# Adaptive-norm transformer block with linear attention and table-coded gated FFN

A Trainium2 kernel in raw Bass, and a series of changes to it. Each change is traced through the code, then its result is given.

The kernel handles eight groups of 512 rows in two passes. Pass A normalises a group, modulates it, projects k, v and q in twelve slots, accumulates the key-value sums and stores the q features to DRAM; pass B forms the attention output and the gated FFN. SP issues the loads and stores, PE the matmuls and transposes into PSUM banks, ACT the activations and PSUM reads, DVE the statistics, the table lookups and the scaling, and Pool further elementwise work and the cross-partition maxima. For the projections and the FFN's gate and up products, operands are split into high and low parts, and three products are summed for each. Counting semaphores, some primed with an initial value, order the engines and the reuse of buffers.

## The inputs

The reference program's inputs, by name, type and shape:

~~~text
L0_attn_hidden_states: float32 [2, 2048, 512]
L0_attn_q_w: float32 [512, 512]
L0_attn_q_b: float32 [512]
L0_attn_k_w: float32 [512, 512]
L0_attn_k_b: float32 [512]
L0_attn_v_w: float32 [512, 512]
L0_attn_v_b: float32 [512]
L0_attn_o_w: float32 [512, 512]
L0_attn_o_b: float32 [512]
L0_ffn_lut: float32 [16]
L0_ffn_gate_idx: int32 [1376, 512]
L0_ffn_up_idx: int32 [1376, 512]
L0_ffn_down_idx: int32 [512, 1376]
L0_c: float32 [2, 512]
L0_wmod: float32 [512, 3072]
~~~

## The kernel

This version passes the check below. Parts that the changes do not touch are left out, as marked.

~~~python
from contextlib import ExitStack
import concourse.bass as bass
from concourse import mybir
ALU = mybir.AluOpType
ACT = mybir.ActivationFunctionType
AX = mybir.AxisListType
F32 = mybir.dt.float32
F16 = mybir.dt.float16
U32 = mybir.dt.uint32
I32 = mybir.dt.int32
RMAX = bass.bass_isa.ReduceOp.max
P = 128
BATCHES, SEQ, HID = 2, 2048, 512
HEADS = 16
HEAD = HID // HEADS
INTER = 1376
TABLE = 16
KC = HID // P
GROUP = 512
TILES = GROUP // P
GROUPS = BATCHES * SEQ // GROUP
PER_BATCH = SEQ // GROUP
FC = -(-INTER // P)
TAIL = INTER - (FC - 1) * P
OUTS = 2 * TILES + KC
LN_EPS = 1e-5
ATTN_EPS = 1e-6
EXPONENT, MAGNITUDE = 0x7F800000, 0x7FFFFFFF
PARTS = 3
PIECES = FC * PARTS
LOOK_0, LOOK_PAIR, LOOK_5, LOOK_6, LOOK_7 = 5, 7, 4, 3, 3
LOOK_A = LOOK_0 + 2 * LOOK_PAIR + LOOK_5 + LOOK_6 + LOOK_7
LOOK_B0 = PIECES - LOOK_A
LOOK_STEPS = [
    ("bit", "m1", 2, None, 0), ("bit", "m2", 4, None, 0), ("bit", "m3", 8, None, 0), ("ones", "m0", None, None, 0),
    ("leaf", "b", 1, None, 4), ("leaf", "w", 0, None, 4), ("leaf", "c", 2, None, 4), ("leaf", "d", 3, None, 4),
    ("pick", "w", "m1", "b", 6), ("pick", "c", "m1", "d", 8), ("leaf", "b", 4, None, 9), ("leaf", "d", 5, None, 10),
    ("pick", "w", "m2", "c", 10), ("pick", "b", "m1", "d", 12), ("leaf", "c", 6, None, 13), ("leaf", "d", 7, None, 14),
    ("pick", "c", "m1", "d", 16), ("pick", "b", "m2", "c", 17), ("pick", "w", "m3", "b", 18),
]
LOOK_BUFS = ("m3", "b", "c", "d", "m0", "m1", "m2")
STEPS = len(LOOK_STEPS)
C_MAX, C_AMAX, C_POW, C_INV = 0, 8, 16, 24
S_K, S_V, S_Q, S_H1, S_H2, S_LUT, S_M0, S_M1 = range(8)
C_SPLIT, C_INV_K, C_INV_V, C_INV_Q, C_NEG_Q, C_INV_G, C_HID, C_INV_D, C_INV_O, C_TMP = 32, 33, 34, 35, 36, 37, 38, 39, 40, 42
def adaln_kernel(nc, x, qwT, qb, kwT, kb, vwT, vb, owT, ob, lut, gateT, upT, downT, cT, wmod, out):
    with ExitStack() as ctx:
        def sb(name, shape, dt):
            return ctx.enter_context(nc.sbuf_tensor(name, shape, dt))
        def sem(name):
            return ctx.enter_context(nc.semaphore(name))
# ... lines 52 to 135 left out
        bank = [ctx.enter_context(nc.psum_tensor(f"bank{i}", [P, HID], F32)) for i in range(8)]
        kv_bank = [bank[6 + i][:, 0:2 * (P + 1)].rearrange("p (k n) -> p k n", k=2) for i in range(2)]
        qp_dram = nc.dram_tensor("qp_dram", (GROUPS, P, KC * GROUP), F32, kind="Internal").ap()
        def sems(names):
            return (sem(n) for n in names.split())
# ... lines 141 to 173 left out
        def chunked(w, k=KC):
            return w.rearrange("(k p) n -> p k n", k=k)
        def flat(v):
            return v.rearrange("p k n -> p (k n)")
        def c1(i):
            return sc[:, bass.ds(i, 1)]
        def rows_of(j):
            return P if j < FC - 1 else TAIL
        def last_use(j):
            return j - 1 if j >= 2 else -j
        def wait_apart(eng, s, n):
            eng.wait_ge(s, n)
            eng.sem_inc(waited, 1)
        def run(extra, at):
            for piece in extra.get(at, ()):
                piece()
        XN_SLOT, XT_SLOT, M_LATE = 3, 5, 1
        ROW_BANK, COL_BANK = (4, 5, 0, 1), (7, 0)
        def primed(eng, pairs):
            for s, n in pairs:
                eng.sem_inc(s, n)
        @block.sync
        def _(sp):
# ... lines 197 to 199 left out
            def load_mod(m):
                sp.dma_start(mod_raw[m], chunked(wmod[:, m * HID:(m + 1) * HID])).then_inc(mod_in[m], 16)
            load_mod(1)
            load_mod(0)
            sp.dma_start(xg[:, 0], xv[0]).then_inc(x_in[0], 16)
            sp.dma_start(raw[0], chunked(kwT)).then_inc(raw_in[0], 16)
            load_mod(2)
# ... lines 207 to 211 left out
            load_mod(5)
            sp.dma_start(xg[:, 1], xv[1]).then_inc(x_in[1], 16)
            load_mod(4)
            load_mod(3)
            def load_indices(j, s):
                m = rows_of(j)
                for w, src in ((0, gateT), (1, upT)):
                    sp.dma_start(ffn_idx[:, j, w, :, 0:m], chunked(src[:, j * P:j * P + m])).then_inc(s, 16)
                sp.dma_start(ffn_idx[0:m, j, 2].rearrange("p k n -> p (k n)"), downT[j * P:j * P + m, :]).then_inc(s, 16)
# ... lines 221 to 228 left out
            for j in range(4, FC):
                if j == FC - 1:
                    sp.wait_ge(consts, 2)
                load_indices(j, idx_rest)
            def stage_a(g, par, load):
                if load:
                    sp.wait_ge(xT_done, 4 * g + 4)
                    sp.dma_start(xg[:, par], xv[g + 2]).then_inc(x_in[par], 16)
                sp.wait_ge(qp_done, 4 * g + 8)
                sp.dma_start(qp_dram[g], flat(qp[:])).then_inc(qp_out, 16)
            stage_a(0, 0, True)
            with sp.Fori(0, 2) as pair:
# ... lines 241 to 245 left out
            sp.wait_ge(xT_done, 4 * 6 + 4)
            sp.dma_start(xg[:, 0], xv[0]).then_inc(x_in[0], 16)
            stage_a(6, 0, False)
            sp.wait_ge(proj_done, OUTS * 7 + 2 * OUTS)
            sp.wait_ge(qp_out, 16 + 16)
            sp.dma_start(flat(q0), qp_dram[0]).then_inc(q0_in, 16)
            stage_a(7, 1, False)
            sp.wait_ge(qp_out, 16 * 8 + 16)
            sp.dma_start(flat(qp[:]), qp_dram[1]).then_inc(q_in, 16)
            sp.wait_ge(x2T_done, 8)
            sp.dma_start(xg[:, 1], xv[1]).then_inc(x_in[1], 16)
            def stage_b(g, par, load, last=False):
                if load:
                    sp.wait_ge(qn_f_done, 4 * g + 8)
                    sp.dma_start(flat(qp[:]), qp_dram[g + 2]).then_inc(q_in, 16)
                if last:
                    for t in range(TILES):
                        sp.wait_ge(y_done, 4 * g + 5 + t)
                        sp.dma_start(ov[g][:, t], xg[:, par, t]).then_inc(last_stored, 16)
                    return
                sp.wait_ge(y_done, 4 * g + 8)
                sp.dma_start(ov[g], xg[:, par]).then_inc(stored[par], 16)
                if load:
                    sp.wait_ge(stored[par], 16 * (g // 2 + 1))
                    sp.dma_start(xg[:, par], xv[g + 2]).then_inc(x_in[par], 16)
            stage_b(0, 0, True)
            sp.wait_ge(looked, 4)
# ... lines 273 to 279 left out
            for par in range(2):
                sp.wait_ge(stored[par], 16 * (GROUPS // 2 - par))
            sp.wait_ge(last_stored, 16 * TILES)
        @block.gpsimd
        def _(pool):
            primed(pool, ((h_done, 4), (kp_done, 4), (qp_done, 4), (nmr_done, 2), (qn_done, 4), (h2_done, 4),
                          (nmr2_done, 2), (hid_done, FC), (y_done, 4)))
            step = [0]
            def link(ins):
                step[0] += 1
                ins.then_inc(pool_step, 1)
                pool.wait_ge(pool_step, step[0])
            link(pool.memset(ident[:], 0.0))
# ... lines 293 to 300 left out
            def all_max(n, count):
                pool.wait_ge(maxed, count)
                pool.partition_all_reduce(c1(C_AMAX + n), c1(C_MAX + n), P, RMAX).then_inc(reduced, 1)
                pool.wait_ge(reduced, count)
            def norm(n, ready, s_ve, s_rstd, s_nmr):
                wait_apart(pool, ready, 4 * n + 4)
                pool.tensor_scalar(ve[:], mv[:, :, 1], 1.0, LN_EPS, ALU.mult, ALU.add).then_inc(s_ve, 1)
                pool.wait_ge(s_ve, n + 1)
                pool.tensor_tensor(rstd[:], ve[:], half[:], ALU.pow).then_inc(s_rstd, 1)
                wait_apart(pool, s_rstd, n + 1)
                pool.tensor_scalar(nmr[:], mv[:, :, 0], -1.0, 0.0, ALU.mult, ALU.add).then_inc(s_nmr, 1)
                pool.wait_ge(s_nmr, 2 * n + 3)
                pool.tensor_tensor(nmr[:], nmr[:], rstd[:], ALU.mult).then_inc(s_nmr, 1)
                wait_apart(pool, s_nmr, 2 * n + 4)
            def xn_a(n, par):
                norm(n, stats_done, ve_done, rstd_done, nmr_done)
                for t in range(TILES):
                    pool.tensor_scalar(xg[:, par, t], xg[:, par, t], rstd[:, t:t + 1], nmr[:, t:t + 1],
                                       ALU.mult, ALU.add).then_inc(xn_done, 1)
            def h_lo_a(n, par, c):
                pool.wait_ge(h_f_done, 4 * n + c + 5)
                pool.tensor_tensor(h[:, par, 1, c], h_f[:, c % 2], h[:, par, 0, c], ALU.subtract).then_inc(h_done, 1)
            def k_bias(g, t):
                pool.wait_ge(k_read, 4 * g + t + 1)
                pool.tensor_tensor(k_t, k_t, kb_row[:], ALU.add).then_inc(k_biased, 1)
            def kp_out(g, t):
                pool.wait_ge(k_act, 4 * g + t + 1)
                pool.tensor_tensor(kp[:, t % 2], k_e, kp[:, t % 2], ALU.add).then_inc(kp_done, 1)
            def qp_sum(g, c):
                pool.wait_ge(q_act, 4 * g + c + 1)
                pool.tensor_tensor(qp[:, c], q_e, qp[:, c], ALU.add).then_inc(qp_done, 1)
            def stage_a(g, par, more, extra={}, late=0):
                for o in range(OUTS):
                    if o < 2 * TILES and o % 2 == 0:
                        k_bias(g, o // 2)
                    if o < 2 * TILES and o % 2 == 1:
                        kp_out(g, o // 2)
                    if more and o == XN_SLOT:
                        xn_a(g + 1, 1 - par)
                    if o >= 2 * TILES:
                        qp_sum(g, o - 2 * TILES)
                    if more and 0 <= o - late - XT_SLOT - 1 < KC:
                        h_lo_a(g + 1, 1 - par, o - late - XT_SLOT - 1)
                    run(extra, o)
            def qn_lo(n, c):
                k = 4 * n + c + 1
                pool.wait_ge(qn_hi_done, k)
                pool.tensor_tensor(qn[:, 1, c], qn_f[:, c % 2], qn[:, 0, c], ALU.subtract).then_inc(qn_done, 1)
            def xob(n, par):
                wait_apart(pool, x_in[par], 64 + 16 * (n // 2 + 1))
                wait_apart(pool, obga_ready, n // PER_BATCH + 1)
                for t in range(TILES):
                    pool.tensor_tensor(xg[:, par, t], xg[:, par, t], obga[:, n // PER_BATCH], ALU.add).then_inc(xob_done, 1)
            def xn_b(n, par, rows):
                norm(n, stats2_done, ve2_done, rstd2_done, nmr2_done)
                wait_apart(pool, x2T_done, 4 * n + 4)
                for t in range(TILES):
                    pool.tensor_scalar(rows[:, t], xg[:, par, t], rstd[:, t:t + 1], nmr[:, t:t + 1],
                                       ALU.mult, ALU.add).then_inc(xn2_done, 1)
            def h_lo_b(n, par, c):
                pool.wait_ge(h2_f_done, 4 * n + c + 5)
                pool.tensor_tensor(h[:, par, 1, c], h_f[:, c % 2], h[:, par, 0, c], ALU.subtract).then_inc(h2_done, 1)
            all_max(S_LUT, 1)
            norm(0, stats_done, ve_done, rstd_done, nmr_done)
# ... lines 365 to 367 left out
            for c in range(KC):
                h_lo_a(0, 0, c)
            pool.wait_ge(h_done, 8)
            all_max(S_Q, 5)
            def h2_max():
                pool.wait_ge(xn_done, 4 * 1 + 4)
                all_max(S_H2, 6)
            def clear_tail():
                pool.wait_ge(cols_done, 2)
                pool.memset(w_ffn[:, (FC - 1) * PARTS * GROUP:PIECES * GROUP], 0).then_inc(consts, 1)
            pool.wait_ge(rows_in, 5 * 16)
            stage_a(0, 0, True, {4: [h2_max, clear_tail]})
            with pool.Fori(0, 2) as pair:
                for par in (1, 0):
                    stage_a(2 * pair + (2 - par), par, True)
            stage_a(5, 1, True)
            def m0_max():
                pool.wait_ge(xn_done, 4 * 7 + 4)
                pool.wait_ge(kp_done, 4 * 6 + 3 + 4)
                pool.wait_ge(k_biased, 4 * 6 + 4)
                all_max(S_M0, 7)
            stage_a(6, 0, True, {6: [m0_max]}, M_LATE)
            stage_a(7, 1, False, {2: [lambda: xob(0, 0)], 5: [lambda: qn_lo(0, 0)], 6: [lambda: qn_lo(0, 1)],
                                  8: [lambda: qn_lo(0, 2)], 9: [lambda: qn_lo(0, 3), lambda: xn_b(0, 0, xg[:, 1])]})
            for c in range(KC):
                h_lo_b(0, 0, c)
            def hid_lo(g, j):
                m, i = rows_of(j), j % 2
                pool.wait_ge(hid_hi_done, FC * g + j + 1)
                pool.tensor_tensor(hid[0:m, i, 1], hid_f[0:m, i], hid[0:m, i, 0], ALU.subtract).then_inc(hid_done, 1)
            def stage_b(g, par, more, load, extra={}):
                n, np = g + 1, 1 - par
                before = {1: [lambda: qn_lo(n, 0)], 2: [lambda: qn_lo(n, 1)], 3: [lambda: qn_lo(n, 2), lambda: xob(n, np)],
# ... lines 401 to 409 left out
                for t in range(TILES):
                    pool.wait_ge(y_read, 4 * g + t + 5)
                    pool.tensor_tensor(xg[:, par, t], xg[:, par, t], y_t[:, t % 2], ALU.add).then_inc(y_done, 1)
            def m1_max():
                pool.wait_ge(h2_done, 4 * 2 + 4 + 1)
                all_max(S_M1, 8)
# ... lines 416 to 423 left out
        def _(act):
# ... lines 425 to 427 left out
            act.activation(silu_c, ct, ACT.Silu).then_inc(silu_done, 1)
            def h_chunk(par, c, h_f_sem, scale, bias):
                act.activation(h[:, par, 0, c], bank[c % 2][:], ACT.Identity, bias=bias, scale=scale)
                act.activation(h_f[:, c % 2], bank[c % 2][:], ACT.Identity, bias=bias, scale=scale).then_inc(h_f_sem, 1)
            def h_a(n, par, c):
                b = n // PER_BATCH
                act.wait_ge(xT_done, 4 * n + c + 1)
                act.wait_ge(h_done, 4 * n + c + 3)
                if c == 0:
                    act.wait_ge(proj_done, OUTS * n + OUTS)
                h_chunk(par, c, h_f_done, modm[:, 0, c, bass.ds(b, 1)], modm[:, 1, c, bass.ds(b, 1)])
            def v_out(g, t):
                act.wait_ge(proj_done, OUTS * g + 2 * t + 2 + 2 * OUTS)
                act.wait_ge(kv_done, 4 * g + t + 3)
                act.activation(v_one[:, t % 2, :, 0:P],
                               bank[2 + (2 * t + 1) % 4][:].rearrange("p (k n) -> p k n", k=KC),
                               ACT.Copy, scale=c1(C_INV_V)).then_inc(v_read, 1)
            def k_out(g, t):
                act.wait_ge(proj_done, OUTS * g + 2 * t + 1 + 2 * OUTS)
                act.wait_ge(k_pos, 4 * g + t + 4)
                act.activation(k_t, bank[2 + 2 * t % 4][:], ACT.Copy, scale=c1(C_INV_K)).then_inc(k_read, 1)
            def k_acts(g, t):
                act.wait_ge(k_biased, 4 * g + t + 1)
                act.wait_ge(kp_done, 4 * g + t + 4)
                act.wait_ge(kv_done, 4 * g + t + 3)
                act.activation(k_e, k_t, ACT.Relu, scale=-1.0).then_inc(k_neg, 1)
                act.activation(kp[:, t % 2], k_t, ACT.Relu).then_inc(k_pos, 1)
                act.wait_ge(k_neg, 4 * g + t + 1)
                act.activation(k_e, k_e, ACT.Exp, scale=-1.0).then_inc(k_act, 1)
            def q_acts(g, c):
                act.wait_ge(proj_done, OUTS * g + 2 * TILES + c + 1 + 2 * OUTS)
                act.wait_ge(qp_done, 4 * g + c + 4)
                if c == 0:
                    act.wait_ge(qp_out, 16 * g + 16)
                src = bank[2 + c]
                act.activation(q_e, src[:], ACT.Relu, bias=qb_neg[:, c:c + 1], scale=c1(C_NEG_Q)).then_inc(q_neg, 1)
                act.activation(qp[:, c], src[:], ACT.Relu, bias=qb_col[:, c:c + 1], scale=c1(C_INV_Q)).then_inc(q_read, 1)
                act.wait_ge(q_neg, 4 * g + c + 1)
                act.activation(q_e, q_e, ACT.Exp, scale=-1.0).then_inc(q_act, 1)
            def stage_a(g, par, more, extra={}, late=0):
                for o in range(OUTS):
                    if o < 2 * TILES and o % 2 == 0:
                        k_out(g, o // 2)
                    if o < 2 * TILES and o % 2 == 1:
                        k_acts(g, o // 2)
                        v_out(g, o // 2)
                    if o >= 2 * TILES:
                        q_acts(g, o - 2 * TILES)
                    if more and 0 <= o - late - XT_SLOT < KC:
                        h_a(g + 1, 1 - par, o - late - XT_SLOT)
                    run(extra, o)
            def qs_all(n, q, s, count):
                act.wait_ge(s, count)
                for c in range(KC):
                    act.activation(q[:, c], q[:, c], ACT.Copy,
                                   scale=ksq[:, bass.ds(n // PER_BATCH, 1), c]).then_inc(qs_done, 1)
            def den(n, c):
                k = 4 * n + c + 1
                act.wait_ge(z_done, k)
                act.wait_ge(qn_done, k + 2)
                act.activation(qn_f[:, c % 2], bank[c % 2][:], ACT.Copy, bias=ATTN_EPS / SEQ).then_inc(z_read, 1)
            def qn_hi(n, c):
                act.wait_ge(qn_f_done, 4 * n + c + 1)
                if c == 0:
                    act.wait_ge(o_done, 4 * n + 4)
                act.activation(qn[:, 0, c], qn_f[:, c % 2], ACT.Copy).then_inc(qn_hi_done, 1)
            def h_b(n, par, c):
                b = n // PER_BATCH
                act.wait_ge(x2T_done, 4 * n + c + 5)
                act.wait_ge(h2_done, 4 * n + c + 3)
                if c == 0:
                    act.wait_ge(up_done, FC * n + FC)
                h_chunk(par, c, h2_f_done, modm[:, 2, c, bass.ds(b, 1)], modm[:, 3, c, bass.ds(b, 1)])
            def row_out(i):
                act.wait_ge(rows_done, i + 1)
                act.activation((ga_row, gb_row)[i // 2][:, i % 2], bank[ROW_BANK[i]][:], ACT.Copy).then_inc(rows_read, 1)
            act.wait_ge(nmr_done, 4)
            for t in range(TILES):
                act.activation(xg[:, 0, t], xg[:, 0, t], ACT.Identity, bias=nmr[:, t:t + 1],
                               scale=rstd[:, t:t + 1]).then_inc(xn_done, 1)
            act.wait_ge(h1_ready, 1)
            for c in range(KC):
                h_a(0, 0, c)
            row_out(0)
            row_out(1)
            stage_a(0, 0, True, {0: [lambda: act.wait_ge(v_ready, 1)], 2: [lambda: row_out(2)], 3: [lambda: row_out(3)],
                                 6: [lambda: act.wait_ge(q_ready, 1)]})
            with act.Fori(0, 2) as pair:
# ... lines 516 to 525 left out
            def silu_gate(g, j):
                m = rows_of(j)
                act.wait_ge(gate_done, FC * g + j + 1)
                act.wait_ge(hid_f_done, FC * g + FC + last_use(j))
                act.activation(silu_g[0:m, j % 2], bank[6][0:m], ACT.Silu, scale=c1(C_INV_G)[0:m]).then_inc(silu_g_done, 1)
            def hid_hi(g, j):
                m, i = rows_of(j), j % 2
                act.wait_ge(hid_f_done, FC * g + j + 1 + FC)
                act.wait_ge(down_done, FC * g + FC + last_use(j))
                act.activation(hid[0:m, i, 0], hid_f[0:m, i], ACT.Copy).then_inc(hid_hi_done, 1)
            def stage_b(g, par, more, load):
                n, np = g + 1, 1 - par
                before = {0: [lambda: den(n, 0)], 1: [lambda: qn_hi(n, 0), lambda: den(n, 1)],
# ... lines 539 to 559 left out
        def _(dve):
            primed(dve, ((kv_read, 2), (look, STEPS), (hid_f_done, FC), (y_read, 4)))
            step = [0]
            def link(ins):
                step[0] += 1
                ins.then_inc(dve_step, 1)
                dve.wait_ge(dve_step, step[0])
            def pow2(n):
                link(dve.tensor_scalar(c1(C_TMP), c1(C_AMAX + n), 1e-30, None, ALU.max))
                bits = c1(C_TMP).bitcast(U32)
                link(dve.tensor_scalar(c1(C_POW + n).bitcast(U32), bits, EXPONENT, None, ALU.bitwise_and))
                link(dve.tensor_scalar(c1(C_INV + n).bitcast(U32), bits, EXPONENT, EXPONENT,
                                       ALU.bitwise_and, ALU.bitwise_xor))
            def absmax(src, n):
                axis = {1: AX.X, 2: AX.XY, 3: AX.XYZ}[len(src.shape) - 1]
                dve.tensor_reduce(c1(C_MAX + n), src, axis, ALU.max, apply_absolute_value=True).then_inc(maxed, 1)
            def weight(i, n, count, col):
                dve.wait_ge(reduced, count)
                pow2(n)
                link(dve.tensor_scalar(c1(C_SPLIT), c1(C_INV + n), 2.0 ** 13, None, ALU.mult))
                link(dve.tensor_scalar(flat(whi[:, i]), flat(raw[i]), c1(C_SPLIT), None, ALU.mult))
                dve.scalar_tensor_tensor(flat(wlo[:, i]), flat(raw[i]), c1(C_SPLIT), flat(whi[:, i]),
                                         ALU.mult, ALU.subtract).then_inc(w_split, 1)
                if n != S_K:
                    inverse(col, n)
            def inverse(col, n):
                link(dve.scalar_tensor_tensor(c1(col), c1(C_POW + S_H1), 2.0 ** -23, c1(C_POW + n), ALU.mult, ALU.mult))
            def mod_columns(s, n):
                src = bank[COL_BANK[s // 2]][:, 0:2 * KC * BATCHES].rearrange("p (s k b) -> p s k b", s=2, k=KC)
                dve.tensor_scalar(mods[:, s], src[:, 0], 1.0, None, ALU.add)
                link(dve.tensor_scalar(mods[:, s + 1], src[:, 1], 1.0, 0.0, ALU.mult, ALU.add))
                absmax(mods[:, s:s + 2], n)
            def mod_scale(s, n):
                pow2(n)
                link(dve.tensor_scalar(c1(C_SPLIT), c1(C_INV + n), 2.0 ** 8, None, ALU.mult))
                link(dve.tensor_scalar(modm[:, s:s + 2].rearrange("p a b c -> p (a b c)"),
                                       mods[:, s:s + 2].rearrange("p a b c -> p (a b c)"), c1(C_SPLIT), None, ALU.mult))
            def stats_a(n, par):
                dve.wait_ge(x_in[par], 16 * (n // 2 + 1))
                dve.wait_ge(nmr_done, 2 * n + 2)
                for t in range(TILES):
                    dve.bn_stats(stats[:, t], xg[:, par, t]).then_inc(stats_raw, 1)
                for t in range(TILES):
                    wait_apart(dve, stats_raw, 4 * n + t + 1)
                    dve.bn_aggr(mv[:, t], stats[:, t]).then_inc(stats_done, 1)
# ... lines 605 to 642 left out
            def h2_columns():
                dve.wait_ge(cols_done, 2)
                mod_columns(2, S_H2)
# ... lines 646 to 654 left out
            def clamp(row, temps):
                sign, size = (temps[:, i].bitcast(U32) for i in range(2))
                link(dve.tensor_scalar(sign.bitcast(F32), row, 0.0, None, ALU.is_ge))
                link(dve.tensor_scalar(size, row.bitcast(U32), MAGNITUDE, None, ALU.bitwise_and))
                link(dve.tensor_scalar(sign.bitcast(F32), sign.bitcast(F32), 2.0, -1.0, ALU.mult, ALU.add))
                link(dve.scalar_tensor_tensor(row, size.bitcast(F32), 0.25, sign.bitcast(F32), ALU.max, ALU.mult))
            def look_step(p, wide, i, done):
                kind, dst, a, b, need = LOOK_STEPS[i]
                words = w_ffn[:, bass.ds(p * GROUP, GROUP * (2 if wide else 1))]
                def buf(k):
                    if k == "w":
                        return words
                    k = LOOK_BUFS.index(k)
                    return look_wide[k] if wide else look_buf[:, k]
                if done + need:
                    dve.wait_ge(look, done + need)
                if kind == "bit":
                    ins = dve.tensor_scalar(buf(dst), words, a, None, ALU.bitwise_and)
                elif kind == "ones":
                    ins = dve.tensor_scalar(buf(dst).bitcast(I32), words.bitcast(I32), 31, 31,
                                            ALU.logical_shift_left, ALU.arith_shift_right)
                elif kind == "leaf":
                    ins = dve.tensor_scalar(buf(dst), buf("m0"), tab_x[:, a:a + 1], tab[:, 2 * a:2 * a + 1],
                                            ALU.bitwise_and, ALU.bitwise_xor)
                else:
                    ins = dve.copy_predicated(buf(dst), buf(a), buf(b))
                ins.then_inc(look, 1)
            def in_twos(first, pieces):
                return [(first + p, p + 1 < pieces) for p in range(0, pieces, 2)]
            def lookup(units, before, share, shares):
                total = len(units) * STEPS
                if share == 0:
                    dve.wait_ge(look, before)
                    dve.sem_clear(look)
                for i in range(total * share // shares, total * (share + 1) // shares):
                    p, wide = units[i // STEPS]
                    look_step(p, wide, i % STEPS, i // STEPS * STEPS)
            def kv_sum(g):
                dve.wait_ge(kv_done, 4 * g + 8)
                for i in range(2):
                    acc = kv[:, g // PER_BATCH, 2 * i:2 * i + 2]
                    dve.wait_ge(kv_read, 2 * g + i + 1)
                    dve.tensor_tensor(acc, acc, kv_bank[i], ALU.add).then_inc(kv_read, 1)
            def stage_a(g, par, more, look=None, extra={}):
                if more:
                    stats_a(g + 1, 1 - par)
                for o in range(OUTS):
                    run(extra, o)
                    if o == OUTS - 2:
                        kv_sum(g)
                    if look:
                        units, before, share, shares = look
                        lookup(units, before, share + o, shares)
            def m_att(b):
                link(dve.tensor_scalar(ksq[:, b], kv[:, b, :, P], 1.0 / SEQ, None, ALU.mult))
                link(dve.tensor_scalar(krec[:], kv[:, b, :, P], 1e-30, None, ALU.max))
                link(dve.reciprocal(krec[:], krec[:]))
                for c in range(KC):
                    a = kv[:, b, c, 0:P]
                    link(dve.scalar_tensor_tensor(a, a, krec[:, c:c + 1], vb_row[:, c * P:(c + 1) * P], ALU.mult, ALU.add))
                    link(dve.tensor_tensor(a, a, same_head[:], ALU.mult))
                dve.sem_inc(att_done, 1)
            def m_attT(b):
                dve.wait_ge(attT_done, b + 1)
                dve.tensor_copy(att_T[b], bank[0][:].rearrange("p (k n) -> p k n", k=KC)).then_inc(attT_read, 1)
            def m_out(b, c):
                dve.wait_ge(m_done, b * KC + c + 1)
                dve.tensor_tensor(m_full[:, b * KC + c], bank[(c + 1) % 2][:], ga_row[:, b], ALU.mult).then_inc(m_read, 1)
            def m_max(b):
                dve.wait_ge(m_read, b * KC + KC)
                absmax(m_full[:, b * KC:b * KC + KC], S_M0 + b)
            def m_scale(b):
                dve.wait_ge(reduced, 7 + b)
                pow2(S_M0 + b)
                link(dve.tensor_scalar(c1(C_SPLIT), c1(C_INV + S_M0 + b), 2.0 ** 13, None, ALU.mult))
                link(dve.tensor_scalar(c1(C_INV_O + b), c1(C_POW + S_M0 + b), 2.0 ** -29, None, ALU.mult))
            def m_cut(b, c):
                c = b * KC + c
                link(dve.tensor_scalar(m_tmp[b], m_full[:, c], c1(C_SPLIT), None, ALU.mult))
                link(dve.tensor_copy(m_split[:, c, 0], m_tmp[b]))
                link(dve.tensor_tensor(m_split[:, c, 1], m_tmp[b], m_split[:, c, 0], ALU.subtract))
            def o_bias(b):
                link(dve.tensor_tensor(obga[:, b], obga[:, b], ga_row[:, b], ALU.mult))
                dve.sem_inc(obga_ready, 1)
            def qn_full(n, q, c):
                k = 4 * n + c + 1
                dve.wait_ge(z_read, k + 4)
                dve.reciprocal(qn_f[:, c % 2], qn_f[:, c % 2]).then_inc(rec_done, 1)
                dve.wait_ge(rec_done, k)
                dve.scalar_tensor_tensor(qn_f[:, c % 2], q[:, c], 2.0 ** 15, qn_f[:, c % 2],
                                         ALU.mult, ALU.mult).then_inc(qn_f_done, 1)
            def x1_tile(n, par, t):
                k = 4 * n + t + 1
                dve.wait_ge(o_done, k + 4)
                dve.wait_ge(xob_done, k)
                dve.scalar_tensor_tensor(xg[:, par, t], bank[t % 2][:], c1(C_INV_O + n // PER_BATCH), xg[:, par, t],
                                         ALU.mult, ALU.add).then_inc(x1_done, 1)
                dve.wait_ge(x1_done, k)
                if t == 0:
                    dve.wait_ge(nmr2_done, 2 * n + 2)
                dve.bn_stats(stats[:, t], xg[:, par, t]).then_inc(stats2_raw, 1)
                wait_apart(dve, stats2_raw, k)
                dve.bn_aggr(mv[:, t], stats[:, t]).then_inc(stats2_done, 1)
            dve.wait_ge(idx_first, 6 * 16)
            pair_steps = -(-LOOK_PAIR // 2) * STEPS
            stage_a(0, 0, True, (in_twos(0, LOOK_0), STEPS, 0, OUTS), {3: [h2_columns], 5: [h2_scales]})
            steps_0 = -(-LOOK_0 // 2) * STEPS
            dve.wait_ge(look, steps_0)
            dve.sem_inc(look, pair_steps - steps_0)
            dve.wait_ge(idx_rest, (FC - 2) * 3 * 16)
            for pair in range(2):
                units = in_twos(LOOK_PAIR * pair + LOOK_0, LOOK_PAIR)
                for par in (1, 0):
                    stage_a(2 * pair + (2 - par), par, True, (units, pair_steps, (1 - par) * OUTS, 2 * OUTS))
            dve.wait_ge(rows_read, 4)
            stage_a(5, 1, True, (in_twos(LOOK_0 + 2 * LOOK_PAIR, LOOK_5), pair_steps, 0, OUTS),
                    {0: [lambda: clamp(ga_row[:, 0], hid_f)], 6: [lambda: m_att(0)], 11: [lambda: m_attT(0)]})
            dve.wait_ge(look, LOOK_5 // 2 * STEPS)
            dve.sem_inc(looked, 1)
            first_6 = LOOK_A - LOOK_7 - LOOK_6
            stage_a(6, 0, True, ([(first_6 + p, False) for p in range(LOOK_6)], LOOK_5 // 2 * STEPS, 0, OUTS),
                    {3: [lambda: m_out(0, 0), lambda: m_out(0, 1)],
                     4: [lambda: m_out(0, 2), lambda: m_out(0, 3)], 5: [lambda: m_max(0)], 6: [lambda: o_bias(0)],
                     8: [lambda: m_scale(0)], 9: [lambda: m_cut(0, 0)], 10: [lambda: m_cut(0, 1)], 11: [lambda: m_cut(0, 2)]})
            def look_7(*shares):
                for share in shares:
                    lookup([(first_6 + LOOK_6 + p, False) for p in range(LOOK_7)], LOOK_6 * STEPS, share, OUTS)
            stage_a(7, 1, False, extra={
                0: [lambda: m_cut(0, 3), lambda: look_7(0, 1), lambda: dve.sem_inc(m_ready, 1)], 1: [lambda: look_7(2, 3)],
                2: [lambda: qn_full(0, q0, 0)], 4: [lambda: qn_full(0, q0, 1)], 6: [lambda: qn_full(0, q0, 2)],
                8: [lambda: qn_full(0, q0, 3), lambda: look_7(4, 5)],
                9: [lambda: x1_tile(0, 0, 0), lambda: look_7(6), lambda: x1_tile(0, 0, 1), lambda: look_7(7),
                    lambda: x1_tile(0, 0, 2), lambda: x1_tile(0, 0, 3)]})
            look_7(8, 9, 10)
            def hid_full(g, j):
                m, i = rows_of(j), j % 2
                k = FC * g + j + 1
                dve.wait_ge(silu_g_done, k + 1)
                dve.wait_ge(up_done, k + 2 * FC)
                dve.wait_ge(hid_done, FC * g + FC + last_use(j))
                dve.scalar_tensor_tensor(hid_f[0:m, i], bank[7][0:m], c1(C_HID)[0:m], silu_g[0:m, i],
                                         ALU.mult, ALU.mult).then_inc(hid_f_done, 1)
            def y_tile(g, t):
                k = 4 * g + t + 1
                dve.wait_ge(y_done, k + 2)
                dve.scalar_tensor_tensor(y_t[:, t % 2], bank[2 + t][:], c1(C_INV_D), gb_row[:, g // PER_BATCH],
                                         ALU.mult, ALU.mult).then_inc(y_read, 1)
            def look_b(share):
                lookup([(PIECES - LOOK_B0 + p, False) for p in range(LOOK_B0)], LOOK_7 * STEPS, share, FC - 3)
            def stage_b(g, par, more, load, looks=False, extra={}, early={}):
                n, np = g + 1, 1 - par
                before = {5: [lambda: x1_tile(n, np, 1)], 6: [lambda: x1_tile(n, np, 3)]}
                after = {0: [lambda: qn_full(n, qp, 0)], 1: [lambda: qn_full(n, qp, 1)], 2: [lambda: qn_full(n, qp, 2)],
                         3: [lambda: qn_full(n, qp, 3)], 4: [lambda: x1_tile(n, np, 0)], 5: [lambda: x1_tile(n, np, 2)]}
                for j in range(FC):
# ... lines 810 to 816 left out
                    if looks and j < FC - 2:
                        if j:
                            look_b(j - 1)
                        else:
                            look_7(11)
                            dve.wait_ge(look, LOOK_7 * STEPS)
                            dve.sem_inc(looked, 1)
                        if j == 5:
                            dve.wait_ge(look, (LOOK_B0 - PARTS) * STEPS)
                            dve.sem_inc(looked, 1)
                        if j == FC - 3:
                            dve.wait_ge(look, LOOK_B0 * STEPS)
                            dve.sem_inc(looked, 1)
                if more:
# ... lines 831 to 849 left out
        def _(pe):
            primed(pe, ((proj_done, 2 * OUTS), (kv_done, 4), (o_done, 4), (x2T_done, 4), (up_done, 2 * FC), (down_done, FC)))
            def three(dst, pairs, start=True, stop=True):
                last = None
                for i, ((a_hi, a_lo), (b_hi, b_lo)) in enumerate(pairs):
                    first, end = start and i == 0, stop and i == len(pairs) - 1
                    pe.matmul(dst, a_hi, b_hi, start=first, stop=False)
                    pe.matmul(dst, a_hi, b_lo, start=False, stop=False)
                    last = pe.matmul(dst, a_lo, b_hi, start=False, stop=end)
                return last
            def turn(src, c, done):
                for t in range(TILES):
                    last = pe.transpose(bank[c % 2][:, t * P:(t + 1) * P], src[:, t, c * P:(c + 1) * P], ident[:])
                last.then_inc(done, 1)
            def xT_a(n, par, c):
                if c == 0:
                    pe.wait_ge(xn_done, 4 * n + 4)
                pe.wait_ge(h_f_done, 4 * n + c + 3)
                turn(xg[:, par], c, xT_done)
            def out_a(g, par, o):
                if o == 0:
                    pe.wait_ge(h_done, 4 * g + 8)
                if o < 4:
                    pe.wait_ge(q_read, 4 * g + o + 1)
                elif o % 2 == 0:
                    pe.wait_ge(k_read, 4 * g + (o - 4) // 2 + 1)
                else:
                    pe.wait_ge(v_read, 4 * g + (o - 5) // 2 + 1)
# ... lines 878 to 882 left out
                else:
                    c = o - 2 * TILES
                    pairs = [((whi[:, 2, k, c * P:(c + 1) * P], wlo[:, 2, k, c * P:(c + 1) * P]), (hi, lo))
                             for k, (hi, lo) in enumerate(h_chunks)]
                three(bank[2 + o % 4][:], pairs).then_inc(proj_done, 1)
            def kv_a(g, t):
                pe.wait_ge(kp_done, 4 * g + t + 5)
                pe.wait_ge(v_read, 4 * g + t + 1)
                if t == 0:
# ... lines 892 to 897 left out
                last.then_inc(kv_done, 1)
            def stage_a(g, par, more, extra={}, late=0, first=False):
                for o in range(OUTS):
                    if first and o in (0, 1, 2 * TILES):
                        pe.wait_ge(w_split, min(o + 1, 3))
                    out_a(g, par, o)
                    if first and o == 3:
                        pe.wait_ge(maxed, 3)
                    if o in (3, 5, 7, 9):
                        kv_a(g, (o - 3) // 2)
                    if more and 0 <= o - late - XT_SLOT < KC:
                        xT_a(g + 1, 1 - par, o - late - XT_SLOT)
                    run(extra, o)
            def m_turn(b):
                pe.wait_ge(att_done, b + 1)
                if b == 0:
                    pe.wait_ge(h_f_done, 4 * 6 + 3 + 4)
                else:
                    pe.wait_ge(x1_done, 4 * 2 + 3)
# ... lines 917 to 919 left out
            def m_prod(b, c):
                if c == 0:
                    pe.wait_ge(ow_in[b], 16)
                    pe.wait_ge(attT_read, b + 1)
                    if b == 0:
                        pe.wait_ge(h_f_done, 4 * 6 + 4 + 4)
                    else:
                        pe.wait_ge(x1_done, 4 * 2 + 4)
# ... lines 928 to 930 left out
            def z_piece(n, q, c):
                pe.wait_ge(qs_done, 4 * n + c + 1)
                if c < 2:
                    pe.wait_ge(h2_f_done, 4 * n + c + 3)
                else:
                    pe.wait_ge(z_read, 4 * n + c + 3)
                pe.matmul(bank[c % 2][:], same_head[:], q[:, c], start=True, stop=True).then_inc(z_done, 1)
# ... lines 938 to 949 left out
            def t_piece(n, rows, c):
                if c == 0:
                    pe.wait_ge(xn2_done, 4 * n + 4)
                if c < 2:
                    pe.wait_ge(x1_done, 4 * n + 3 + c)
                else:
                    pe.wait_ge(h2_f_done, 4 * n + c + 3)
                turn(rows, c, x2T_done)
# ... lines 958 to 966 left out
            def row(i, s):
                pe.wait_ge(mod_in[s], 16)
                for k in range(KC):
                    last = pe.matmul(bank[ROW_BANK[i]][:], silu_cr[:, k, i % 2], mod_raw[s][:, k],
                                     start=(k == 0), stop=(k == KC - 1))
                last.then_inc(rows_done, 1)
# ... lines 973 to 983 left out
            def row_b(b):
                pe.wait_ge(h_f_done, 4 + 3 + b)
                row(2 + b, 5)
            def columns_b():
                pe.wait_ge(rows_read, 3)
                columns(2, 4)
# ... lines 990 to 1003 left out
            def gate_up(g, par, j, w, dst):
                m = rows_of(j)
                pairs = [((ffn[:, j, w, k, 0:m, 0], ffn[:, j, w, k, 0:m, 1]), (h[:, par, 0, k], h[:, par, 1, k]))
                         for k in range(KC)]
                return three(dst[0:m], pairs)
            def gate(g, par, j):
                if j == 0:
                    pe.wait_ge(h2_done, 4 * g + 8)
                pe.wait_ge(silu_g_done, FC * g + j + 1)
                gate_up(g, par, j, 0, bank[6]).then_inc(gate_done, 1)
            def up(g, par, j):
                pe.wait_ge(hid_f_done, FC * g + FC + j)
                gate_up(g, par, j, 1, bank[7]).then_inc(up_done, 1)
# ... lines 1017 to 1067 left out
_INS = ["x", "qwT", "qb", "kwT", "kb", "vwT", "vb", "owT", "ob", "lut", "gateT", "upT", "downT", "cT", "wmod"]
def kernel(**inputs):
# ... lines 1070 to 1073 left out
    def t(name):
        return np.ascontiguousarray(np.asarray(inputs[name]).T)
    def a(name):
        return np.ascontiguousarray(np.asarray(inputs[name]))
# ... lines 1078 to 1086 left out
    for name in _INS:
        arrays[f"in_{name}"] = laid[name]
        args.append(nc.dram_tensor(f"in_{name}", laid[name].shape, _mybir.dt.from_np(laid[name].dtype),
                                   kind="ExternalInput").ap())
    args.append(nc.dram_tensor("out_0", laid["x"].shape, _mybir.dt.float32, kind="ExternalOutput").ap())
# ... lines 1092 to 1095 left out
~~~

## The check

Each version is built for the chip and then run in the instruction-level simulator with its race detector on. The run must end, and the outputs must be finite and agree with the reference within bounds. A version can fail by a data race (a PSUM bank conflict among them), a semaphore race, a deadlock, NaN or inf, wrong values, a read of memory that it has not written, or a refusal by the build. The simulator fills memory that was never written with NaN and refuses most reads of bytes that still belong to an earlier tile.

## Change 1, to the kernel above

This one passes the check and is taken as given; a later change starts from it.

~~~diff
--- before.py
+++ after.py
@@ -689,6 +689,19 @@
                 for i in range(total * share // shares, total * (share + 1) // shares):
                     p, wide = units[i // STEPS]
                     look_step(p, wide, i % STEPS, i // STEPS * STEPS)
+            def k_bias(g, t):
+                dve.wait_ge(proj_done, OUTS * g + 2 * t + 1 + 2 * OUTS)
+                dve.wait_ge(k_pos, 4 * g + t + 4)
+                dve.scalar_tensor_tensor(k_t, bank[2 + 2 * t % 4][:], c1(C_INV_K), kb_row[:], ALU.mult, ALU.add).then_inc(k_read, 1)
+            def kp_out(g, t):
+                dve.wait_ge(k_act, 4 * g + t + 1)
+                dve.tensor_tensor(kp[:, t % 2], k_e, kp[:, t % 2], ALU.add).then_inc(kp_done, 1)
+            def qp_sum(g, c):
+                dve.wait_ge(q_act, 4 * g + c + 1)
+                dve.tensor_tensor(qp[:, c], q_e, qp[:, c], ALU.add).then_inc(qp_done, 1)
+            def h_lo_a(n, par, c):
+                dve.wait_ge(h_f_done, 4 * n + c + 5)
+                dve.tensor_tensor(h[:, par, 1, c], h_f[:, c % 2], h[:, par, 0, c], ALU.subtract).then_inc(h_done, 1)
             def kv_sum(g):
                 dve.wait_ge(kv_done, 4 * g + 8)
                 for i in range(2):
~~~

## Change 2, on top of change 1

~~~diff
--- before.py
+++ after.py
@@ -312,35 +312,16 @@
                 pool.wait_ge(s_nmr, 2 * n + 3)
                 pool.tensor_tensor(nmr[:], nmr[:], rstd[:], ALU.mult).then_inc(s_nmr, 1)
                 wait_apart(pool, s_nmr, 2 * n + 4)
-            def xn_a(n, par):
+            def norm_a(n):
+                wait_apart(pool, xn_done, 4 * n)
                 norm(n, stats_done, ve_done, rstd_done, nmr_done)
-                for t in range(TILES):
-                    pool.tensor_scalar(xg[:, par, t], xg[:, par, t], rstd[:, t:t + 1], nmr[:, t:t + 1],
-                                       ALU.mult, ALU.add).then_inc(xn_done, 1)
             def h_lo_a(n, par, c):
                 pool.wait_ge(h_f_done, 4 * n + c + 5)
                 pool.tensor_tensor(h[:, par, 1, c], h_f[:, c % 2], h[:, par, 0, c], ALU.subtract).then_inc(h_done, 1)
-            def k_bias(g, t):
-                pool.wait_ge(k_read, 4 * g + t + 1)
-                pool.tensor_tensor(k_t, k_t, kb_row[:], ALU.add).then_inc(k_biased, 1)
-            def kp_out(g, t):
-                pool.wait_ge(k_act, 4 * g + t + 1)
-                pool.tensor_tensor(kp[:, t % 2], k_e, kp[:, t % 2], ALU.add).then_inc(kp_done, 1)
-            def qp_sum(g, c):
-                pool.wait_ge(q_act, 4 * g + c + 1)
-                pool.tensor_tensor(qp[:, c], q_e, qp[:, c], ALU.add).then_inc(qp_done, 1)
             def stage_a(g, par, more, extra={}, late=0):
                 for o in range(OUTS):
-                    if o < 2 * TILES and o % 2 == 0:
-                        k_bias(g, o // 2)
-                    if o < 2 * TILES and o % 2 == 1:
-                        kp_out(g, o // 2)
                     if more and o == XN_SLOT:
-                        xn_a(g + 1, 1 - par)
-                    if o >= 2 * TILES:
-                        qp_sum(g, o - 2 * TILES)
-                    if more and 0 <= o - late - XT_SLOT - 1 < KC:
-                        h_lo_a(g + 1, 1 - par, o - late - XT_SLOT - 1)
+                        norm_a(g + 1)
                     run(extra, o)
             def qn_lo(n, c):
                 k = 4 * n + c + 1
@@ -384,7 +365,7 @@
             def m0_max():
                 pool.wait_ge(xn_done, 4 * 7 + 4)
                 pool.wait_ge(kp_done, 4 * 6 + 3 + 4)
-                pool.wait_ge(k_biased, 4 * 6 + 4)
+                pool.wait_ge(k_read, 4 * 6 + 4)
                 all_max(S_M0, 7)
             stage_a(6, 0, True, {6: [m0_max]}, M_LATE)
             stage_a(7, 1, False, {2: [lambda: xob(0, 0)], 5: [lambda: qn_lo(0, 0)], 6: [lambda: qn_lo(0, 1)],
@@ -442,12 +423,8 @@
                 act.activation(v_one[:, t % 2, :, 0:P],
                                bank[2 + (2 * t + 1) % 4][:].rearrange("p (k n) -> p k n", k=KC),
                                ACT.Copy, scale=c1(C_INV_V)).then_inc(v_read, 1)
-            def k_out(g, t):
-                act.wait_ge(proj_done, OUTS * g + 2 * t + 1 + 2 * OUTS)
-                act.wait_ge(k_pos, 4 * g + t + 4)
-                act.activation(k_t, bank[2 + 2 * t % 4][:], ACT.Copy, scale=c1(C_INV_K)).then_inc(k_read, 1)
             def k_acts(g, t):
-                act.wait_ge(k_biased, 4 * g + t + 1)
+                act.wait_ge(k_read, 4 * g + t + 1)
                 act.wait_ge(kp_done, 4 * g + t + 4)
                 act.wait_ge(kv_done, 4 * g + t + 3)
                 act.activation(k_e, k_t, ACT.Relu, scale=-1.0).then_inc(k_neg, 1)
@@ -464,13 +441,19 @@
                 act.activation(qp[:, c], src[:], ACT.Relu, bias=qb_col[:, c:c + 1], scale=c1(C_INV_Q)).then_inc(q_read, 1)
                 act.wait_ge(q_neg, 4 * g + c + 1)
                 act.activation(q_e, q_e, ACT.Exp, scale=-1.0).then_inc(q_act, 1)
+            def xn_a(n, par, t):
+                if t == 0:
+                    act.wait_ge(nmr_done, 2 * n + 4)
+                act.activation(xg[:, par, t], xg[:, par, t], ACT.Identity, bias=nmr[:, t:t + 1],
+                               scale=rstd[:, t:t + 1]).then_inc(xn_done, 1)
             def stage_a(g, par, more, extra={}, late=0):
                 for o in range(OUTS):
-                    if o < 2 * TILES and o % 2 == 0:
-                        k_out(g, o // 2)
                     if o < 2 * TILES and o % 2 == 1:
+                        v_out(g, o // 2)
                         k_acts(g, o // 2)
-                        v_out(g, o // 2)
+                    if more and o == XN_SLOT:
+                        for t in range(TILES):
+                            xn_a(g + 1, 1 - par, t)
                     if o >= 2 * TILES:
                         q_acts(g, o - 2 * TILES)
                     if more and 0 <= o - late - XT_SLOT < KC:
@@ -708,16 +691,25 @@
                     acc = kv[:, g // PER_BATCH, 2 * i:2 * i + 2]
                     dve.wait_ge(kv_read, 2 * g + i + 1)
                     dve.tensor_tensor(acc, acc, kv_bank[i], ALU.add).then_inc(kv_read, 1)
-            def stage_a(g, par, more, look=None, extra={}):
+            def stage_a(g, par, more, look=None, extra={}, late=0):
                 if more:
                     stats_a(g + 1, 1 - par)
                 for o in range(OUTS):
+                    if o < 2 * TILES and o % 2 == 1:
+                        k_bias(g, o // 2)
+                    if o in (2, 4, 6, 8):
+                        kp_out(g, o // 2 - 1)
+                    if o > 2 * TILES:
+                        qp_sum(g, o - 2 * TILES - 1)
+                    if more and 0 <= o - late - XT_SLOT - 1 < KC:
+                        h_lo_a(g + 1, 1 - par, o - late - XT_SLOT - 1)
                     run(extra, o)
                     if o == OUTS - 2:
                         kv_sum(g)
                     if look:
                         units, before, share, shares = look
                         lookup(units, before, share + o, shares)
+                qp_sum(g, KC - 1)
             def m_att(b):
                 link(dve.tensor_scalar(ksq[:, b], kv[:, b, :, P], 1.0 / SEQ, None, ALU.mult))
                 link(dve.tensor_scalar(krec[:], kv[:, b, :, P], 1e-30, None, ALU.max))
@@ -788,7 +780,7 @@
             stage_a(6, 0, True, ([(first_6 + p, False) for p in range(LOOK_6)], LOOK_5 // 2 * STEPS, 0, OUTS),
                     {3: [lambda: m_out(0, 0), lambda: m_out(0, 1)],
                      4: [lambda: m_out(0, 2), lambda: m_out(0, 3)], 5: [lambda: m_max(0)], 6: [lambda: o_bias(0)],
-                     8: [lambda: m_scale(0)], 9: [lambda: m_cut(0, 0)], 10: [lambda: m_cut(0, 1)], 11: [lambda: m_cut(0, 2)]})
+                     8: [lambda: m_scale(0)], 9: [lambda: m_cut(0, 0)], 10: [lambda: m_cut(0, 1)], 11: [lambda: m_cut(0, 2)]}, M_LATE)
             def look_7(*shares):
                 for share in shares:
                     lookup([(first_6 + LOOK_6 + p, False) for p in range(LOOK_7)], LOOK_6 * STEPS, share, OUTS)
~~~

This moves the k bias, the kp and qp sums and the h low parts from Pool to DVE, and the normalisation of xg from Pool to ACT. Two things are to be checked: whether norm, called from norm_a or xn_b, rewrites rstd and nmr only after ACT's xn_a has read them, and whether DVE's slot order in stage_a lets every wait among DVE, ACT and PE be met.

norm writes rstd and nmr, and ACT's xn_a reads both after `act.wait_ge(nmr_done, 2 * n + 4)`: 2 primed and 2 from each norm up to n. norm_a(n) begins with `wait_apart(pool, xn_done, 4 * n)`, four tiles for each earlier group. xn_b has no such wait, but m0_max, earlier on Pool, waits for xn_done 4 * 7 + 4 = 32, all eight groups. Both callers write after ACT's reads.

k_bias(g, t) is in DVE's slot 2t + 1 and gives the k_read that k_acts needs in ACT's slot 2t + 1 and out_a in PE's slot 2t + 4. kp_out(g, t) follows in slot 2t + 2, ahead of kv_a(g, t) in PE's slot 2t + 3. With late 0, h_a for chunk c, ACT's slot 5 + c, needs h_lo_a of chunk c - 2, DVE's slot 4 + c. q_acts(g, c) in slot 8 + c needs qp_sum(g, c - 1) in DVE's slot 8 + c, which waits for ACT's slot 7 + c. Extras follow these calls, so qp_sum(7, 0) precedes x1_tile in slot 9. Each wait looks to earlier work, and no circle closes.

Verdict: it passes the check.

Result: the version passed the check.

## Change 3, on top of change 2

~~~diff
--- before.py
+++ after.py
@@ -333,6 +333,7 @@
                 for t in range(TILES):
                     pool.tensor_tensor(xg[:, par, t], xg[:, par, t], obga[:, n // PER_BATCH], ALU.add).then_inc(xob_done, 1)
             def xn_b(n, par, rows):
+                wait_apart(pool, xn_done, 4 * GROUPS)
                 norm(n, stats2_done, ve2_done, rstd2_done, nmr2_done)
                 wait_apart(pool, x2T_done, 4 * n + 4)
                 for t in range(TILES):
@@ -678,10 +679,12 @@
                 dve.scalar_tensor_tensor(k_t, bank[2 + 2 * t % 4][:], c1(C_INV_K), kb_row[:], ALU.mult, ALU.add).then_inc(k_read, 1)
             def kp_out(g, t):
                 dve.wait_ge(k_act, 4 * g + t + 1)
-                dve.tensor_tensor(kp[:, t % 2], k_e, kp[:, t % 2], ALU.add).then_inc(kp_done, 1)
+                dve.wait_ge(k_pos, 4 * g + t + 5)
+                dve.scalar_tensor_tensor(kp[:, t % 2], k_e, 1.0, kp[:, t % 2], ALU.min, ALU.add).then_inc(kp_done, 1)
             def qp_sum(g, c):
                 dve.wait_ge(q_act, 4 * g + c + 1)
-                dve.tensor_tensor(qp[:, c], q_e, qp[:, c], ALU.add).then_inc(qp_done, 1)
+                dve.wait_ge(q_read, 4 * g + c + 5)
+                dve.scalar_tensor_tensor(qp[:, c], q_e, 1.0, qp[:, c], ALU.min, ALU.add).then_inc(qp_done, 1)
             def h_lo_a(n, par, c):
                 dve.wait_ge(h_f_done, 4 * n + c + 5)
                 dve.tensor_tensor(h[:, par, 1, c], h_f[:, c % 2], h[:, par, 0, c], ALU.subtract).then_inc(h_done, 1)
~~~

This makes xn_b wait on xn_done before norm, and makes kp_out and qp_sum wait on k_pos and q_read and cap the exponential at 1.0 before adding. Two things are to be checked: whether 4 * g + t + 5 and 4 * g + c + 5 are the counts k_pos and q_read reach for that same tile, and whether xn_done reaches 4 * GROUPS without depending on xn_b.

k_bias(0, 0) waits for k_pos 4 before k_acts(0, 0) can start, and tile 1 waits for 5, the first Relu into kp; k_pos starts at 4. k_acts(g, t) therefore brings 4 * g + t + 5. out_a needs q_read 4 in slot 3 of group 0, before any q_acts, and group 1 starts at 5, so q_acts(g, c) brings 4 * g + c + 5. Each Relu stands on ACT ahead of the Exp whose k_act or q_act is already awaited, so the new waits need no further work. That Exp is taken of -relu(-x), at most 0, so `ALU.min` with 1.0 leaves the sum relu(x) + exp(min(x, 0)).

GROUPS is 8, so xn_b asks for xn_done 32. The increments come from ACT, whose xn_a waits for nmr_done from norm_a and for nothing of xn_b. m0_max asks for the same 32 in Pool's stage_a(6), and the first xn_b stands in stage_a(7). The count is already met when xn_b arrives.

Verdict: it passes the check.

Result: the version passed the check.

## Change 4, on top of change 2

~~~diff
--- before.py
+++ after.py
@@ -32,13 +32,14 @@
 LOOK_A = LOOK_0 + 2 * LOOK_PAIR + LOOK_5 + LOOK_6 + LOOK_7
 LOOK_B0 = PIECES - LOOK_A
 LOOK_STEPS = [
-    ("bit", "m1", 2, None, 0), ("bit", "m2", 4, None, 0), ("bit", "m3", 8, None, 0), ("ones", "m0", None, None, 0),
-    ("leaf", "b", 1, None, 4), ("leaf", "w", 0, None, 4), ("leaf", "c", 2, None, 4), ("leaf", "d", 3, None, 4),
-    ("pick", "w", "m1", "b", 6), ("pick", "c", "m1", "d", 8), ("leaf", "b", 4, None, 9), ("leaf", "d", 5, None, 10),
-    ("pick", "w", "m2", "c", 10), ("pick", "b", "m1", "d", 12), ("leaf", "c", 6, None, 13), ("leaf", "d", 7, None, 14),
-    ("pick", "c", "m1", "d", 16), ("pick", "b", "m2", "c", 17), ("pick", "w", "m3", "b", 18),
+    ("bit", "m1", 2, None, 0), ("bit", "m2", 4, None, 0), ("ones", "m0", None, None, 0),
+    ("leaf", "b", 1, None, 3), ("leaf", "r", 0, None, 3), ("leaf", "c", 2, None, 3), ("leaf", "d", 3, None, 3),
+    ("pick", "r", "m1", "b", 5), ("pick", "c", "m1", "d", 7), ("leaf", "b", 4, None, 8), ("leaf", "d", 5, None, 9),
+    ("pick", "r", "m2", "c", 9), ("pick", "b", "m1", "d", 11), ("leaf", "c", 6, None, 12), ("leaf", "d", 7, None, 13),
+    ("bit", "m0", 8, None, 15), ("pick", "c", "m1", "d", 15), ("pick", "b", "m2", "c", 17),
+    ("pick", "r", "m0", "b", 18), ("store", None, "r", None, 19),
 ]
-LOOK_BUFS = ("m3", "b", "c", "d", "m0", "m1", "m2")
+LOOK_BUFS = ("r", "b", "c", "d", "m0", "m1", "m2")
 STEPS = len(LOOK_STEPS)
 C_MAX, C_AMAX, C_POW, C_INV = 0, 8, 16, 24
 S_K, S_V, S_Q, S_H1, S_H2, S_LUT, S_M0, S_M1 = range(8)
@@ -333,6 +334,7 @@
                 for t in range(TILES):
                     pool.tensor_tensor(xg[:, par, t], xg[:, par, t], obga[:, n // PER_BATCH], ALU.add).then_inc(xob_done, 1)
             def xn_b(n, par, rows):
+                wait_apart(pool, xn_done, 4 * GROUPS)
                 norm(n, stats2_done, ve2_done, rstd2_done, nmr2_done)
                 wait_apart(pool, x2T_done, 4 * n + 4)
                 for t in range(TILES):
@@ -645,8 +647,6 @@
                 kind, dst, a, b, need = LOOK_STEPS[i]
                 words = w_ffn[:, bass.ds(p * GROUP, GROUP * (2 if wide else 1))]
                 def buf(k):
-                    if k == "w":
-                        return words
                     k = LOOK_BUFS.index(k)
                     return look_wide[k] if wide else look_buf[:, k]
                 if done + need:
@@ -659,6 +659,8 @@
                 elif kind == "leaf":
                     ins = dve.tensor_scalar(buf(dst), buf("m0"), tab_x[:, a:a + 1], tab[:, 2 * a:2 * a + 1],
                                             ALU.bitwise_and, ALU.bitwise_xor)
+                elif kind == "store":
+                    ins = dve.tensor_copy(words, buf(a))
                 else:
                     ins = dve.copy_predicated(buf(dst), buf(a), buf(b))
                 ins.then_inc(look, 1)
@@ -678,10 +680,12 @@
                 dve.scalar_tensor_tensor(k_t, bank[2 + 2 * t % 4][:], c1(C_INV_K), kb_row[:], ALU.mult, ALU.add).then_inc(k_read, 1)
             def kp_out(g, t):
                 dve.wait_ge(k_act, 4 * g + t + 1)
-                dve.tensor_tensor(kp[:, t % 2], k_e, kp[:, t % 2], ALU.add).then_inc(kp_done, 1)
+                dve.wait_ge(k_pos, 4 * g + t + 5)
+                dve.scalar_tensor_tensor(kp[:, t % 2], k_e, 1.0, kp[:, t % 2], ALU.min, ALU.add).then_inc(kp_done, 1)
             def qp_sum(g, c):
                 dve.wait_ge(q_act, 4 * g + c + 1)
-                dve.tensor_tensor(qp[:, c], q_e, qp[:, c], ALU.add).then_inc(qp_done, 1)
+                dve.wait_ge(q_read, 4 * g + c + 5)
+                dve.scalar_tensor_tensor(qp[:, c], q_e, 1.0, qp[:, c], ALU.min, ALU.add).then_inc(qp_done, 1)
             def h_lo_a(n, par, c):
                 dve.wait_ge(h_f_done, 4 * n + c + 5)
                 dve.tensor_tensor(h[:, par, 1, c], h_f[:, c % 2], h[:, par, 0, c], ALU.subtract).then_inc(h_done, 1)
@@ -767,7 +771,7 @@
             dve.wait_ge(look, steps_0)
             dve.sem_inc(look, pair_steps - steps_0)
             dve.wait_ge(idx_rest, (FC - 2) * 3 * 16)
-            for pair in range(2):
+            with dve.Fori(0, 2) as pair:
                 units = in_twos(LOOK_PAIR * pair + LOOK_0, LOOK_PAIR)
                 for par in (1, 0):
                     stage_a(2 * pair + (2 - par), par, True, (units, pair_steps, (1 - par) * OUTS, 2 * OUTS))
~~~

This builds each lookup in a buffer r and stores it to w_ffn last, rolls DVE's pair loop into a Fori, and adds waits to xn_b, kp_out and qp_sum. Two things are to be checked: whether the need counts in LOOK_STEPS cover every reuse of r and m0 and tensor_copy keeps the bits, and whether waits and slices computed from pair, kv_sum's included, are right each iteration.

Counting LOOK_STEPS from 1, r is written by step 5 and picked into by steps 8, 12 and 19, which wait for 5, 9 and 18; the store, step 20, waits for 19. The last leaf to read m0 is step 15, and `("bit", "m0", 8, None, 15)` waits for it. It reads words, which no step but the store rewrites. VectorE's queue is strict FIFO (the Trainium skill, "PSUM — Partial Sum Buffer"), so these counts name the right steps. The next unit adds 20. tensor_copy keeps the bits: the Trainium skill's "VectorE: DVE Perf Modes" gives data copied as INT32 the same bytes.

g runs 1, 2, 3, 4. Share 0 falls only on par 1, slot 0, where lookup waits for look 80 and clears it. Each trip makes 4 units of 20 steps, and sem_inc raised 60 to 80 beforehand. Pieces start at 5 and 12. `g // PER_BATCH` gives 0, 0, 0, 1, and kv_read, primed with 2, meets 2 * g + i + 1. The added k_pos and q_read counts are those of the same tile's Relu; m0_max already awaited xn_done 32.

Verdict: it passes the check.

Result: the version passed the check.
